# A change to a kernel

A Trainium2 kernel in raw Bass for eight cores. Each change is traced through the code before it is run; then its result is given, and at the end why.

## The inputs

From the reference program:

~~~python
kernel_name = 'mk_metaformer_d1_conv_nchw384_0df0a3'
~~~

The reference program's inputs, by name, type and shape, before any split over the cores:

~~~text
x: float32 [8, 384, 32, 32]
L0_conv_qkv_w: float32 [384, 1152]
L0_conv_qkv_b: float32 [1152]
L0_conv_proj_w: float32 [384, 384]
L0_conv_proj_b: float32 [384]
L0_conv_mlp_w1: float32 [2, 192]
L0_conv_mlp_b1: float32 [192]
L0_conv_mlp_w2: float32 [192, 8]
L0_conv_mlp_b2: float32 [8]
L0_ffn_W1: float32 [1536, 384]
L0_ffn_b1: float32 [1536]
L0_ffn_W2: float32 [384, 1536]
L0_ffn_b2: float32 [384]
~~~

## The kernel

This version passes the check below. Parts that the changes do not touch are left out, as marked.

~~~python
from contextlib import ExitStack
import concourse.bass as bass
from concourse import mybir
F32 = mybir.dt.float32
F16 = mybir.dt.float16
ALU = mybir.AluOpType
ACT = mybir.ActivationFunctionType
AX_X = mybir.AxisListType.X
P = 128
B, C, HT, WD = 8, 384, 32, 32
CORES = B
N = HT * WD
KC = C // P
HEADS = 8
D = C // HEADS
PAIRS = HEADS // 2
SEAT = P // 2
NT = N // P
RT = P // WD
HALF = N // 2
HT2 = NT // 2
MLP = max(32, C // 2)
MH = MLP // 2
FF = 4 * C
FK = FF // P
QB, QEPS = 128.0, 1e-5
CLIP = QB - QEPS
GROUPS = 5
FB = (B // GROUPS) * GROUPS
G1, G2 = FF // GROUPS, C // GROUPS
# ... lines 31 to 39 stand in the diff
QBUF = PAIRS
KEEP = 6
Z = 5
UNITS = 2 * PAIRS
QH, QL, KH, KL = range(4)
FOLD = C // 2
# ... lines 46 to 48 left out
LOTS = [[(0, r + n, c) for n in range(LOT)] for r in range(0, FK, LOT) for c in range(KC)]
LOTS += [[(1, r, c + n) for n in range(LOT // KC) for r in range(KC)] for c in range(0, FK, LOT // KC)]
SIGNS = (FK, FF // HALF * KC)
LOTS1 = sum(lot[0][0] == 0 for lot in LOTS)
LAST = UNITS - 1
# ... lines 54 to 93 left out
    sign1.4 e6.6 sign1.5 sign1.6 sign1.7 sign1.8 split e6.7 s7.1 sums6 e7.2 e7.0 lot6 parts5 e7.1 s7.4 e7.3 parts6
    e7.5 e7.4 lot7 lot8 square1.0.0 e7.6 square1.0.1 square1.0.2 e7.7 lot9 sums7 lot10 lot11 var1.0 parts7 high1.0.0
    high1.0.1 high1.0.2 fa0.0 fa1.0 square1.1.0 square1.1.1 fa2.0 square1.1.2 fa3.0 fa4.0 var1.1 fa5.0 fa6.0 fa7.0
    high1.1.0 high1.1.1 high1.1.2 fa8.0 fa9.0 fa10.0 fa11.0 fa0.1 fa1.1 fa2.1 fa3.1 fa4.1 fa5.1 fa6.1 fa7.1 fa8.1
    fa9.1 fa10.1 fa11.1""")
# ... lines 99 to 105 stand in the diff
PV_AT = {tuple(at): n for n, at in enumerate(at for kind, *at in PE_ORDER if kind == "pv")}
OUTS = [(m, f) for f in range(2) for m in range(KC)]
SHARED_OUTS = (2,)
OWN_OUTS = (0, 1, 3, 4, 5)
FINISH = (("above", 0), ("above", 1), ("both", 2), ("above", 3), ("above", 4), ("above", 5), ("below", 0), ("below", 1),
          ("below", 3), ("below", 4), ("below", 5))
PIECES = [(m, f, slice(f * HALF, (f + 1) * HALF)) for m, f in OUTS[:-1]]
PIECES += [(KC - 1, 1, slice(HALF + n * HALF // 2, HALF + (n + 1) * HALF // 2)) for n in range(2)]
# ... lines 114 to 120 stand in the diff
        if step[0] not in WITH_TILE:
            continue
        small = step in (("ot", LAST), ("rb", LAST)) or step[0] in ("mean", "var", "rstd") and step[1:] == (1, 1)
        slot = RING + count[1] % 2 if small else count[0] % RING
        places[("qk", *step[1:]) if step[0] == "qkh" else step] = (slot, uses[slot])
        uses[slot] += 1
        count[small] += 1
    return places
PLACE = ring_places()
def metaformer(nc, x, qkv_w, qkv_b, proj_w, proj_b, mlp_w1, mlp_b1, mlp_w2, mlp_b2, W1, b1, W2, b2, live_in, out):
    x_v = x.rearrange("(k p) h w -> p k (h w)", p=P)
    out_v = out.rearrange("(k p) h w -> p k (h w)", p=P)
    tab = nc.dram_tensor("tab", (HEADS, PTS), F32, kind="Internal").ap()
    es = ExitStack()
    def sbuf(name, shape, dt=F32):
        return es.enter_context(nc.sbuf_tensor(name, shape, dt))
    def sem(name):
        return es.enter_context(nc.semaphore(name))
    with es:
        program(nc, sbuf, sem, es, x_v, out_v, tab, qkv_w, qkv_b, proj_w, proj_b, mlp_w1, mlp_b1, mlp_w2, mlp_b2,
                W1, b1, W2, b2, live_in)
def program(nc, sbuf, sem, es, x_v, out_v, tab, qkv_w, qkv_b, proj_w, proj_b, mlp_w1, mlp_b1, mlp_w2, mlp_b2,
            W1, b1, W2, b2, live_in):
    ident, mean_w = (sbuf(n, [P, P]) for n in ("ident", "mean_w"))
    idh = sbuf("idh", [P, P], F16)
    pick = sbuf("pick", [P, 2])
    eps = sbuf("eps", [P, 2])
    t = sbuf("t", [P, KC, N])
    xn = sbuf("xn", [P, 2, KC, N], F16)
    bias = sbuf("bias", [P, 2, 2, ROW])
    room = sbuf("room", [P, 7680])
    qk = sbuf("qk", [P, QBUF, 4, N], F16)
    v = sbuf("v", [P, NT, HEADS, SEAT])
    zp = sbuf("zp", [P, Z, 2, HALF])
    xo = sbuf("xo", [P, PAIRS, N])
    quot = sbuf("quot", [P, HALF])
    bv = quot[:, 0:C]
    std, rstd = (sbuf(n, [P, NT]) for n in ("std", "rstd"))
# ... lines 159 to 168 stand in the diff
    mask = [sbuf(f"mask{i}", [P, rows[i], GROUPS]) for i in range(2)]
    prod = [sbuf(f"prod{i}", [P, rows[i], GROUPS]) for i in range(2)]
    part = sbuf("part", [P, FK, FOLD_TO])
    rs, rm, live = ([sbuf(f"{n}{i}", [P, rows[i]]) for i in range(2)] for n in ("rs", "rm", "live"))
    gs, gm = ([sbuf(f"{n}{i}", [P, GROUPS]) for i in range(2)] for n in ("gs", "gm"))
    def f16(flat, cols):
        return flat.bitcast(F16).rearrange("p (k n) -> p k n", n=cols)
    QKC = 2 * HEADS * SEAT
    WC = QKC + C
    wh = f16(room[:, 0:KC * WC // 2], WC)
    wl = f16(room[:, KC * WC // 2:KC * WC], WC)
    wtmp = room[:, KC * WC:KC * (WC + 3 * C)].rearrange("p (k n) -> p k n", n=3 * C)
    raw_cols, cols = FK * C, (C, FF)
    raw = [room[:, 0:raw_cols].rearrange("p (k n) -> p k n", n=n) for n in cols]
    sg = [xn[:, :, :, :].rearrange("p s k n -> p (s k n)")[:, 0:raw_cols].rearrange("p (k n) -> p k n", n=n)
          for n in cols]
    w1t = f16(room[:, raw_cols:raw_cols + KC * FF // 2], FF)
    wph, wpl = (f16(room[:, n * PAIRS * C // 2:(n + 1) * PAIRS * C // 2], C) for n in range(2))
    w2t = f16(room[:, PAIRS * C:PAIRS * C + FK * C // 2], C)
    made = bias[:, 1, :, :].rearrange("p h n -> p (h n)")
# ... lines 189 to 191 left out
    CH = 2 * HALF
    HID = 6
    hid = [(made[0:MH, c * CH:(c + 1) * CH] if c < HID else v_flat[0:MH, (c - HID) * CH:(c - HID + 1) * CH])
           .rearrange("p (a n) -> p a n", a=2) for c in range(TCH)]
    pre = [qk_flat[0:MH, c * CH:(c + 1) * CH].rearrange("p (a y x) -> p a y x", a=2, x=PITCH) for c in range(TCH)]
    tab_s = zp_flat[:, 4 * N:4 * N + 2 * HALF].rearrange("p (r n) -> p r n", r=2)
    small = made[:, HID * CH:]
    steps_y, at_y, at_x = (small[0:MH, 2 * PITCH * n:2 * PITCH * (n + 1)] for n in range(3))
    at_y, at_x = (a.rearrange("p (a n) -> p a n", a=2) for a in (at_y, at_x))
    small = small[:, 6 * PITCH:]
    w1c = small[0:MH, 0:4].rearrange("p (k a) -> p k a", a=2)
# ... lines 203 to 208 stand in the diff
    xc = [xo[:, 0:KC, :], qk_flat[:, 0:KC * N].rearrange("p (k n) -> p k n", n=N)]
    sq = [zp_flat[:, 0:KC * N].rearrange("p (k n) -> p k n", n=N),
          qk_flat[:, KC * N:2 * KC * N].rearrange("p (k n) -> p k n", n=N)]
    xs = [[zp_flat[:, KC * N + f * HALF:KC * N + (f + 1) * HALF] for f in range(2)],
          [room[:, PAIRS * C + FK * C // 2:raw_cols][:, 0:HALF]] * 2]
    fold = xn[:, :, :, :].rearrange("p s k n -> p (s k n)").bitcast(F32)[:, raw_cols // 2:raw_cols // 2 + BLOCK * FOLD]\
        .rearrange("p (k n) -> p k n", n=FOLD)
    y = bias[:, :, :, :].rearrange("p s h n -> p (s h n)")[:, 0:FK * N].rearrange("p (f k n) -> p k f n", f=2, n=HALF)
    y2 = xo
    NV = NT * HEADS * SEAT // HALF
    h = [(v_flat[:, n * HALF:(n + 1) * HALF] if n < NV else qk_flat[:, (n - NV) * HALF:(n - NV + 1) * HALF])
         .bitcast(F16).rearrange("p (s n) -> p s n", s=2) for n in range(2 * FK)]
    ring = [es.enter_context(nc.psum_tensor(f"ring{i}", [P, 2 * HALF], F32)) for i in range(RING)]
    acc = es.enter_context(nc.psum_tensor("acc", [P, 2, HALF], F32))
# ... lines 223 to 230 stand in the diff
             "t_ready", "xo_high", "xo_low", "qkb_pads", "bv_in",
             "max0", "max1", "am0", "am1", "link0", "link1",
             "s_ready0", "s_ready1", "bound", "g_ready", "hh_ready", "hl_ready", "clipped", "out_ready", "scaled",
             "shared_clipped", "shared_out", "y_part", "fb_done", "y2_ready",
             "out_done")
    S = {n: sem("s_" + n) for n in names}
    x_in = [sem(f"x_in{k}") for k in range(KC)]
    pre_ready = [sem(f"pre_ready{i}") for i in range(2)]
    raw_in = [sem(f"raw_in{i}") for i in range(2)]
    bias_in = [sem(f"bias_in{p}") for p in range(PAIRS)]
    max_in = [sem(f"max_in{i}") for i in range(2)]
    def taken(eng, tile):
        slot, c = PLACE[tile]
        eng.wait_ge(free[slot], c + 1)
        if slot >= RING and c == 0:
            eng.wait_ge(S["osb_ready"], UNITS - 1 + slot - RING)
        return tiles[slot], ready[slot]
    def filled(eng, tile):
        slot, c = PLACE[tile]
        eng.wait_ge(ready[slot], c + 1)
        return tiles[slot], free[slot]
    def read(eng, tile):
        slot, c = PLACE[tile]
        eng.wait_ge(free[slot], c + 2)
    def backwards(a):
        return bass.AP(a.tensor, a.offset + a.shape[1] - 1, [list(a.ap[0]), [-1, a.shape[1]]])
    def half(f):
        return slice(f * HALF, (f + 1) * HALF)
    def unit(u):
        return u // 2, u % 2
    def seat(hh):
        return slice(hh * SEAT, (hh + 1) * SEAT)
    def rows_of(a, at, heads, lines):
        dims = [list(d) for d in a.ap]
        return bass.AP(a.tensor, a.offset + at, [*dims[:heads], [PITCH, lines], [1, WD]])
    def image(a, heads=1):
        return a.rearrange("p (h y x) -> p h y x", h=heads, x=WD) if heads > 1 else \
            a.rearrange("p (y x) -> p y x", x=WD)
    def score_bias(u, j):
        p, f = unit(u)
        return rows_of(bias[:, p % 2, :, :], (RT * j + (HT // 2) * (1 - f)) * PITCH, 2, HT // 2)
    def max_bias(u, hh, i):
        p, f = unit(u)
        return rows_of(bias[:, p % 2, hh, :], (HT - RT - RT * (HT2 * f + i)) * PITCH, 1, HT)
    PARTS = [(k, a) for a in (0, QKC) for k in range(KC)]
    def weight_views(k, a):
        if a == 0:
            return (wtmp[:, k, 0:2 * C].rearrange("p (b d) -> p b d", d=D),
                    *(w[:, k, 0:QKC].rearrange("p (b d) -> p b d", d=SEAT)[:, :, 0:D] for w in (wh, wl)))
        return wtmp[:, k, 2 * C:], wh[:, k, a:], wl[:, k, a:]
    def remainder(eng, ops, ln, f, k, done):
        n = (2 * ln + f) * KC + k
        eng.wait_ge(S["xh_ready"], n + 1)
        ops.tensor_tensor(xn[:, 1, k, half(f)], xc[ln][:, k, half(f)], xn[:, 0, k, half(f)], ALU.subtract)\
            .then_inc(S[done], 1)
    FOLDS = FK // BLOCK * 5
    whole = [MH, 2, TDY, PITCH]
    def pre_chunk(eng, ops, c):
        eng.wait_ge(S["coord"], 7)
        ops.tensor_tensor(pre[c], at_y[:, :, c * TDY:(c + 1) * TDY].unsqueeze(3).to_broadcast(whole),
                          at_x.unsqueeze(2).to_broadcast(whole), ALU.add).then_inc(pre_ready[c % 2], 1)
    def probs(u, j):
        return zp[:, (u * NT + j) % Z, :, :]
    def lines(a):
        return a.rearrange("p h (y x) -> p h y x", x=WD)
    def probs_free(eng, u, j):
        n = u * NT + j
        if n >= Z:
            eng.wait_ge(S["pv_done"], PV_AT[divmod(n - Z, NT)] + 1)
# ... lines 300 to 307 stand in the diff
            if i < 2:
                if i == 1:
                    sp.wait_ge(S["signs"], FK)
                else:
# ... lines 312 to 318 stand in the diff
                sp.dma_start(wp[SEAT * hh:SEAT * hh + D, :, :],
                             proj_w.rearrange("(p t d) n -> t d p n", t=2, d=D)[hh]).then_inc(S["wp_in"], 16)
        with nc.allow_non_contiguous_dma(reason="biases by partition"):
            for k in range(2):
                sp.dma_start(w1c[:, k, :], mlp_w1[k].rearrange("(a p) -> p a", a=2)).then_inc(S["mlp_in"], 16)
            sp.dma_start(b1c, mlp_b1.rearrange("(a p) -> p a", a=2)).then_inc(S["mlp_in"], 16)
            for k in range(KC):
                sp.dma_start(t[:, k, :], x_v[:, k, :]).then_inc(x_in[k], 16)
            sp.wait_ge(S["pads"], 2)
            sp.dma_start(w2p[:, :, 0:HEADS], mlp_w2.rearrange("(a p) n -> p a n", a=2)).then_inc(S["mlp2_in"], 16)
            for c in range(RT):
                sp.dma_start(b2c[c * 32:c * 32 + HEADS, :], mlp_b2.rearrange("(p a) -> p a", a=1))\
# ... lines 331 to 340 stand in the diff
            for c in range(RT):
                sp.dma_start(tab.rearrange("h (r c n) -> c h r n", r=2, c=RT)[c], tab_s[c * 32:c * 32 + HEADS, :, :])\
                    .then_inc(S["tab_out"], 16)
# ... lines 344 to 354 stand in the diff
                if (u, j) not in POOLED:
                    read(sp, ("s", u, j))
            sp.wait_ge(S["pool_added"], sum(at <= (u, NT - 1) for at in POOLED))
            load_bias(sp, p, range(RT))
# ... lines 359 to 363 left out
        for i, n in enumerate(OWN_OUTS):
            m, f = OUTS[n]
            sp.wait_ge(S["out_ready"], i + 1)
            sp.dma_start(out_v[:, m, half(f)], t[:, m, half(f)]).then_inc(S["out_done"], 16)
        sp.wait_ge(S["out_done"], 16 * 2 * KC)
    @block.gpsimd
    def _(pool):
        nc.gpsimd.iota(steps_y[:, 0:PITCH], [[-1, PITCH]], base=HT - 1, channel_multiplier=0,
                       allow_small_or_imprecise_dtypes=True).then_inc(S["iotas"], 1)
        nc.gpsimd.memset(w2p, 0.0).then_inc(S["pads"], 1)
        nc.gpsimd.memset(b2c, 0.0).then_inc(S["pads"], 1)
# ... lines 375 to 381 stand in the diff
            if n:
                pool.wait_ge(S["masks"], n)
            nc.gpsimd.affine_select(out=tile, in_=tile, compare_op=op, fill=fill, base=base, pattern=pattern,
                                    channel_multiplier=step).then_inc(S["masks"], 1)
            n += 1
        def clear(tile, value=0.0):
            nonlocal n
            nc.gpsimd.memset(tile, value).then_inc(S["masks"], 1)
            n += 1
        clear(ident[:, :])
        shape(ident[:, :], 0, [[-1, P]], 1)
        clear(pick[:, :])
        shape(pick[:, :], -D, [[-SEAT, 2]], 1)
        clear(qkb_cs[:, :])
        for hh in range(2):
            shape(qkb_cs[:, PAIRS:], -D - SEAT * hh, [[0, PAIRS]], 1, CS)
        for c in range(1, TCH, 2):
            pre_chunk(pool, nc.gpsimd, c)
        for s, (k, a) in enumerate(PARTS):
# ... lines 401 to 403 left out
            pool.wait_ge(S["lifted"], 1 + s // KC)
            src, high, rest = weight_views(k, a)
            nc.gpsimd.tensor_tensor(rest, src, high, ALU.subtract).then_inc(S["wl_ready"], 1)
        pool.wait_ge(S["tab_made"], TCH)
        nc.gpsimd.memset(v[:, :, :, D:], 1.0).then_inc(S["ones"], 1)
        for i, g in enumerate((G1, G2)):
            clear(mask[i][:, :, :], 1.0)
            for base, mult in ((0, 1), (g - 1, -1)):
                shape(mask[i][:, :, :], base, [[mult * P, rows[i]], [-mult * g, GROUPS]], mult, 0.0, ALU.is_ge)
# ... lines 413 to 419 stand in the diff
                if n == FOLD_TO and i and not block:
                    pool.wait_ge(S["gsums"], 1)
                if folds:
                    pool.wait_ge(S["folded"], folds)
                to = fold[:, :, 0:n] if n > FOLD_TO else part[:, at, :]
                nc.gpsimd.tensor_tensor(to, src[:, :, 0:n], src[:, :, n:2 * n], ALU.add).then_inc(S["folded"], 1)
                src, n, folds = fold, n // 2, folds + 1
        def clear_pads():
            for j in range(NT):
                if (3, j) not in POOLED:
                    read(pool, ("s", 3, j))
# ... lines 431 to 434 left out
        def quotients_rest(u):
            p, f = unit(u)
            pool.wait_ge(S["xo_high"], u + 1)
            nc.gpsimd.tensor_tensor(xo_parts[:, p, f, 1, :], quot[:, :], xo_parts[:, p, f, 0, :], ALU.subtract)\
# ... lines 439 to 445 stand in the diff
            remainder(pool, nc.gpsimd, ln, f, k, "xl_pool")
        does = {"pads": clear_pads, "split": split_rest, "parts": quotients_rest, "s": add_bias, "fold": fold_rows,
                "rest": rest}
        for kind, *at in POOL_ORDER:
            does[kind](*at)
        for i, n in enumerate(SHARED_OUTS):
            m, f = OUTS[n]
            pool.wait_ge(S["shared_clipped"], len(SHARED_OUTS))
            nc.gpsimd.tensor_tensor(t[:, m, half(f)], t[:, m, half(f)], y2[:, m, half(f)], ALU.add)\
                .then_inc(S["shared_out"], 1)
    @block.tensor
    def _(pe):
        def table_chunk(c):
            pe.wait_ge(S["hid_ready"], c + 1)
            g = 32 * (c % RT)
            for a in range(2):
# ... lines 462 to 467 stand in the diff
            nc.tensor.matmul(buf[:, 0:HALF], mean_w[:, :], xs[ln][f], start=True, stop=True).then_inc(done, 1)
        def variances(ln, f):
            buf, done = taken(pe, ("var", ln, f))
            pe.wait_ge(S["sqs_ready"], (2 * ln + f + 1) * (KC - 1))
# ... lines 472 to 475 left out
        def spread_rstd(ln, f):
            buf, done = taken(pe, ("rstd", ln, f))
            pe.wait_ge(S["rstd_ready"], 2 * ln + f + 1)
            for i in range(HT2):
                c = f * HT2 + i
                last = nc.tensor.matmul(buf[:, i * P:(i + 1) * P], rstd[:, c:c + 1].to_broadcast([P, P]), ident[:, :],
# ... lines 482 to 487 left out
        def project_qk(s, p, f):
            buf, done = taken(pe, ("qk", s, p)) if f == 0 else (tiles[PLACE["qk", s, p][0]], ready[PLACE["qk", s, p][0]])
            at = (s * PAIRS + p) * P
            for n, (w, x_s, k) in enumerate(terms):
                if (s, p) == (0, 0) and n < KC:
                    pe.wait_ge(S["xh_ready"], f * KC + k + 1)
                elif (s, p, f) == (0, 0, 0) and n < 2 * KC:
                    pe.wait_ge(S["wl_ready"], k + 1)
# ... lines 496 to 505 left out
        def project_v(n2):
            buf, done = taken(pe, ("v", n2))
            if n2 == 0:
                pe.wait_ge(S["wl_ready"], 2 * KC)
                pe.wait_ge(S["xh_ready"], 2 * KC)
                normalised(0, 1)
            for e in range(2):
                at = (2 * n2 + e) * P
                for n, (w, s, k) in enumerate(terms):
                    last = nc.tensor.matmul(buf[:, e * HALF:e * HALF + C], xn[:, s, k, at:at + P], w[:, k, QKC:WC],
                                            start=n == 0, stop=n == len(terms) - 1)
            last.then_inc(done, 1)
        def max_scores(u, n):
            p, f = unit(u)
            i, hh = divmod(n, 2)
            if n == 0:
                pe.wait_ge(S["qh_ready"], 2 * (p + 1))
            buf, done = taken(pe, ("m", u, n))
# ... lines 524 to 528 left out
        def turn_maxima(u):
            buf, done = taken(pe, ("ct", u))
            read(pe, ("m", u, NT - 1))
            nc.tensor.transpose(buf[0:2 * HT2, 0:P], cm[:, u % 2, :], ident[:, :]).then_inc(done, 1)
# ... lines 533 to 544 left out
        def values(u, j):
# ... lines 546 to 548 left out
            if first:
                if u == 0:
                    pe.wait_ge(S["ones"], 1)
                    pe.wait_ge(S["tab_ready"], 2)
# ... lines 553 to 567 left out
        def spread_sums(u):
            buf, done = taken(pe, ("rb", u))
            read(pe, ("ot", u)) if u == LAST else pe.wait_ge(S["rc_ready"], u + 1)
# ... lines 571 to 580 left out
        def turn_lot(q):
            buf, done = taken(pe, ("lot", q))
            i = LOTS[q][0][0]
            if q in (0, LOTS1):
                pe.wait_ge(S["idh_ready"], 1)
                pe.wait_ge(S["signs"], sum(SIGNS[:i + 1]))
# ... lines 587 to 590 left out
        def project_out(step, m, f, pairs):
            buf, done = taken(pe, (step, m, f))
# ... lines 593 to 600 left out
        def project_most(m, f):
            project_out("pa", m, f, range(PAIRS - 1))
        def project_last(m, f):
            project_out("pb", m, f, range(PAIRS - 1, PAIRS))
        def first_layer(o, f):
            buf, done = taken(pe, ("fa", o, f))
            if o == f == 0:
                read(pe, ("lot", LOTS1 - 1))
# ... lines 609 to 617 left out
        def spread_max(s):
            buf, done = taken(pe, ("gam", s))
            pe.wait_ge(S[f"am{s}"], 1)
            nc.tensor.matmul(buf[:, 0:P], am1[:, s:s + 1].to_broadcast([P, P]), ident[:, :], start=True, stop=True)\
                .then_inc(done, 1)
        def second_layer(pieces):
            bufs = []
            for n in pieces:
                m, f, at = PIECES[n]
                if f == 0:
                    buf, done = taken(pe, ("fb", m))
                else:
                    buf, done = tiles[PLACE["fb", m][0]], S["fb_done"]
                if n == len(PIECES) - 1:
                    read(pe, ("fb", m))
                bufs.append((m, f, at, buf[:, bank_of(n)], done))
            for k in range(FK):
                for s in range(2):
                    pe.wait_ge(S[("hh_ready", "hl_ready")[s]], bufs[0][1] * FK + k + 1)
                    for m, f, at, buf, done in bufs:
                        src = h[f * FK + k][:, s, at.start - f * HALF:at.stop - f * HALF]
                        last = nc.tensor.matmul(buf, w2t[:, k, m * P:(m + 1) * P], src,
                                                start=k == 0 and s == 0, stop=k == FK - 1 and s == 1)
                        if k == FK - 1 and s == 1:
                            last.then_inc(done, 1)
        def keep_clock(n):
            for _ in range(n):
                nc.tensor.matmul(acc[:, 0, 0:P], mean_w[:, :], mean_w[:, :], start=True, stop=True)
        pe.wait_ge(S["consts"], 3)
# ... lines 647 to 652 stand in the diff
            variances(0, f)
        pe.wait_ge(S["masks"], 4)
        for f in range(2):
            spread_rstd(0, f)
        does = {"qkh": project_first, "qk": project_second, "v": project_v, "m": max_scores, "ct": turn_maxima, "s": scores, "pv": values,
                "ot": turn_sums, "rb": spread_sums, "gsum": group_sums, "lot": turn_lot, "pa": project_most,
                "pb": project_last, "fa": first_layer, "mean": means, "var": variances, "rstd": spread_rstd}
# ... lines 660 to 670 left out
    def _(act):
        def square(ln, f, k):
            if k < KC - 1:
                act.wait_ge(S["xc_ready"], (2 * ln + f) * (KC - 1) + k + 1)
            else:
                read(act, ("mean", ln, f))
            nc.scalar.activation(sq[ln][:, k, half(f)], xc[ln][:, k, half(f)], ACT.Square).then_inc(S["sq_ready"], 1)
        def deviation(ln, f):
            buf, done = filled(act, ("var", ln, f))
            nc.scalar.activation(std[:, f * HT2:(f + 1) * HT2], buf[:, 0:HT2], ACT.Sqrt, bias=eps[:, ln:ln + 1])\
                .then_inc(done, 1)
        def high_part(ln, f, k):
            if ln == 1 and k == 0:
                filled(act, ("lot", len(LOTS) - 1))
            if k < KC - 1:
                act.wait_ge(S["xn_ready"], (2 * ln + f) * (KC - 1) + k + 1)
            else:
                read(act, ("rstd", ln, f))
            nc.scalar.activation(xn[:, 0, k, half(f)], xc[ln][:, k, half(f)], ACT.Copy).then_inc(S["xh_ready"], 1)
        def qk_high(s, p):
# ... lines 691 to 697 stand in the diff
            buf, done = filled(act, ("ct", u))
            if u >= 2:
                act.wait_ge(max_in[u % 2], 32 * (u // 2))
            nc.scalar.activation(ct[:, u % 2, :], buf[0:2 * HT2, 0:P], ACT.Copy, scale=-1.0 / CS).then_inc(done, 1)
            p, f = unit(u)
            read(act, ("ct", u))
            for hh in range(2):
                act.dma_start(qk[SEAT * hh + D:SEAT * hh + D + 1, p, QH, half(1 - f)],
                              ct[hh * HT2:(hh + 1) * HT2, u % 2, :]).then_inc(max_in[u % 2], 16)
        def scores_out(u, j):
            buf, done = filled(act, ("s", u, j))
            probs_free(act, u, j)
            nc.scalar.activation(probs(u, j), buf[:, :].rearrange("p (h n) -> p h n", h=2), ACT.Copy).then_inc(done, 1)
        def exponentials(u, j):
            if (u, j) in POOLED:
                act.wait_ge(S["pool_added"], POOLED.index((u, j)) + 1)
            else:
                read(act, ("s", u, j))
            nc.scalar.activation(probs(u, j), probs(u, j), ACT.Exp, scale=SCALE).then_inc(S["p_ready"], 1)
        def products_out(u):
# ... lines 718 to 720 left out
            if u < LAST:
# ... lines 722 to 724 left out
                for hh in range(2):
                    row = xo[SEAT * hh + D:SEAT * hh + D + 1, p, half(f)]
                    act.dma_start(sums[:, hh, :], row.rearrange("o (t i) -> o t i", i=HT2)).then_inc(S["sums_in"], 16)
        def quotients_high(u):
            p, f = unit(u)
# ... lines 730 to 736 stand in the diff
        def split_weights():
            act.wait_ge(S["wp_lifted"], 1)
            act.wait_ge(S["signs"], sum(SIGNS))
            nc.scalar.activation(wph, wp, ACT.Copy).then_inc(S["wp_high"], 1)
        def take_signs(i, n):
            act.wait_ge(S["chain"], 5 * (i + 1))
            if i == 1 and n == 0:
                filled(act, ("lot", LOTS1 - 1))
            r, part = divmod(n, SIGNS[i] // rows[i])
            at = slice(None) if i == 0 else half(part)
            nc.scalar.activation(sg[i][:, r, at], raw[i][:, r, at], ACT.Sign, bias=rm[i][:, r:r + 1],
                                 scale=live[i][:, r:r + 1]).then_inc(S["signs"], 1)
        def lot_out(q):
            buf, done = filled(act, ("lot", q))
# ... lines 751 to 754 left out
        def first_out(o, f):
            buf, done = filled(act, ("fa", o, f))
            if o == 0:
                for j in range(NT):
# ... lines 759 to 766 stand in the diff
                nc.scalar.activation(y[:, o, f, at], buf[:, at], ACT.Identity, bias=b1s[:, o:o + 1])\
                    .then_inc(done if n == parts - 1 else S["y_part"], 1)
        def second_out(n):
            m, f, at = PIECES[n]
            if f == 0:
                buf, done = filled(act, ("fb", m))
            else:
                buf, done = tiles[PLACE["fb", m][0]], S["y2_ready"]
                act.wait_ge(S["fb_done"], n - KC + 1)
            nc.scalar.activation(y2[:, m, at], buf[:, bank_of(n)], ACT.Identity, bias=b2s[:, m:m + 1]).then_inc(done, 1)
        for s in free:
            act.sem_inc(s, 1)
        def high_weights(parts):
            for k, a in parts:
                src, high, _ = weight_views(k, a)
                nc.scalar.activation(high, src, ACT.Copy, scale=WS).then_inc(S["wh_ready"], 1)
        for c in range(TCH):
            act.wait_ge(pre_ready[c % 2], c // 2 + 1)
            nc.scalar.activation(hid[c], pre[c].rearrange("p a y x -> p a (y x)"), ACT.Gelu).then_inc(S["hid_ready"], 1)
# ... lines 786 to 788 left out
        act.wait_ge(S["tab_out"], 16 * RT)
        load_bias(act, 0, range(RT // 2, RT))
        act.wait_ge(S["wqkv_in"], 16)
# ... lines 792 to 798 left out
        act.wait_ge(S["masks"], 2)
        nc.scalar.activation(idh[:, :], ident[:, :], ACT.Copy).then_inc(S["idh_ready"], 1)
        does = {"qk": qk_high, "ct": maxima_out, "s": scores_out, "e": exponentials, "sums": products_out,
                "sign": take_signs, "lot": lot_out, "fa": first_out, "square": square, "var": deviation,
# ... lines 803 to 806 left out
        for f in range(2):
            for k in range(FK):
# ... lines 809 to 821 left out
    def _(dve):
        def channel_sum(ln, f):
            for k in range(KC):
                dve.wait_ge(x_in[k], 16) if ln == 0 else read(dve, ("pb", k, f))
                if k > 0:
# ... lines 827 to 829 left out
                    nc.vector.tensor_tensor(xs[ln][f], t[:, 0, half(f)] if k == 1 else xs[ln][f], t[:, k, half(f)],
                                            ALU.add).then_inc(S["xs_ready"], 1)
        def centred(ln, f, k):
            buf, done = filled(dve, ("mean", ln, f))
            nc.vector.tensor_tensor(xc[ln][:, k, half(f)], t[:, k, half(f)], buf[:, 0:HALF], ALU.subtract)\
                .then_inc(S["xc_ready"] if k < KC - 1 else done, 1)
        def square_sum(ln, f):
            for k in range(1, KC):
# ... lines 838 to 841 left out
                nc.vector.tensor_tensor(sq[ln][:, 0, half(f)], sq[ln][:, 0, half(f)], sq[ln][:, k, half(f)], ALU.add)\
                    .then_inc(S["sqs_ready"], 1)
        def inverse(ln, f):
            read(dve, ("var", ln, f))
            at = slice(f * HT2, (f + 1) * HT2)
            nc.vector.reciprocal(rstd[:, at], std[:, at]).then_inc(S["rstd_ready"], 1)
        def normalise(ln, f, k):
            buf, done = filled(dve, ("rstd", ln, f))
            nc.vector.tensor_tensor(xc[ln][:, k, half(f)], xc[ln][:, k, half(f)], buf[:, 0:HALF], ALU.mult)\
# ... lines 851 to 853 left out
        def qk_rest(s, p):
            buf, done = filled(dve, ("qk", s, p))
            c = s * PAIRS + p
            dve.wait_ge(S["qh_ready"], 2 * p + s + 1)
            nc.vector.scalar_tensor_tensor(out=qk[:, p, KL if s else QL, :],
                                           in0=buf[:, :] if s else backwards(buf[:, :]), scalar=qkb[:, c:c + 1],
                                           in1=qk[:, p, KH if s else QH, :], op0=ALU.add, op1=ALU.subtract)\
                .then_inc(done, 1)
        def v_out(n2):
            buf, done = filled(dve, ("v", n2))
            if n2 == 0:
                dve.wait_ge(S["bv_in"], 16)
            for e in range(2):
                last = nc.vector.scalar_tensor_tensor(out=v[:, 2 * n2 + e, :, 0:D],
                                                      in0=buf[:, e * HALF:e * HALF + C].rearrange("p (h d) -> p h d", d=D),
                                                      scalar=1.0 / WS, in1=bv.rearrange("p (h d) -> p h d", d=D),
                                                      op0=ALU.mult, op1=ALU.add)
            last.then_inc(done, 1)
        def row_max(u, n):
# ... lines 873 to 879 stand in the diff
                                           scalar=-3.0e38, op0=ALU.add, op1=ALU.max,
                                           accum_out=cm[:, u % 2, to:to + 1]).then_inc(done, 1)
        def add_bias(u, j):
            buf, done = filled(dve, ("s", u, j))
            probs_free(dve, u, j)
            nc.vector.tensor_tensor(lines(probs(u, j)), image(buf[:, :], 2), score_bias(u, j), ALU.add)\
                .then_inc(done, 1)
        def divide(u):
            p, f = unit(u)
            buf, done = filled(dve, ("rb", u))
            if u:
                dve.wait_ge(S["xo_low"], u)
            nc.vector.tensor_tensor(quot[:, :], xo[:, p, half(f)], buf[:, 0:HALF], ALU.mult).then_inc(done, 1)
        def inverse_sums(u):
# ... lines 894 to 897 left out
            buf, done = filled(dve, ("ot", u))
# ... lines 899 to 905 left out
        def row_sums(i):
            shape = [P, rows[i], GROUPS]
            dve.wait_ge(S["folded"], FOLDS * (i + 1))
            dve.wait_ge(S["masks"], 7 + 3 * (i + 1))
            link(nc.vector.tensor_reduce(out=rs[i][:, :], in_=part[:, :, :].rearrange("p (k b) n -> p k (b n)", k=rows[i]),
                                         axis=AX_X, op=ALU.add))
            link(nc.vector.tensor_tensor(prod[i][:, :, :], mask[i][:, :, :],
                                         rs[i][:, :].unsqueeze(2).to_broadcast(shape), ALU.mult))
            nc.vector.tensor_reduce(out=gs[i][:, :], in_=prod[i][:, :, :].rearrange("p k g -> p g k"), axis=AX_X,
                                    op=ALU.add).then_inc(S["gsums"], 1)
            link(nc.vector.tensor_reduce(out=live[i][:, :], in_=mask[i][:, :, :], axis=AX_X, op=ALU.add))
        def group_means(i):
            g, shape = (G1, G2)[i], [P, rows[i], GROUPS]
            buf, done = filled(dve, ("gsum", i))
            nc.vector.tensor_scalar(gm[i][:, :], buf[:, 0:GROUPS], -float(C) / (g * cols[i]), None, ALU.mult)\
                .then_inc(done, 1)
            read(dve, ("gsum", i))
            link(nc.vector.tensor_tensor(prod[i][:, :, :], mask[i][:, :, :],
                                         gm[i][:, :].unsqueeze(1).to_broadcast(shape), ALU.mult))
            link(nc.vector.tensor_reduce(out=rm[i][:, :], in_=prod[i][:, :, :], axis=AX_X, op=ALU.add))
        def residual(step, m, f):
            buf, done = filled(dve, (step, m, f))
            if step == "pa" and m == 0:
                dve.wait_ge(S["t_ready"], KC)
            if step == "pb":
                read(dve, ("pa", m, f))
            nc.vector.scalar_tensor_tensor(out=t[:, m, half(f)], in0=buf[:, 0:HALF], scalar=1.0 / WS,
                                           in1=t[:, m, half(f)], op0=ALU.mult, op1=ALU.add).then_inc(done, 1)
# ... lines 934 to 940 left out
        def scale_of(s, n):
# ... lines 942 to 944 left out
            buf, done = filled(dve, ("gam", s))
            nc.vector.tensor_reduce(out=gam[:, s:s + 1], in_=buf[:, 0:P], axis=AX_X, op=ALU.max).then_inc(done, 1)
            read(dve, ("gam", s))
            nc.vector.tensor_scalar(ge[:, s:s + 1], gam[:, s:s + 1], QEPS, 1.0 / QB, ALU.add, ALU.mult)\
# ... lines 949 to 951 left out
        def first_max(o, f):
            if (o, f) == (FK - 1, 1):
                dve.wait_ge(S["y_part"], 1)
                largest(y[:, o, f, 0:HALF // 2], 0, f * FK + o)
                read(dve, ("fa", o, f))
                largest(y[:, o, f, HALF // 2:], 0, f * FK + o + 1)
                return
            read(dve, ("fa", o, f))
            largest(y[:, o, f, :], 0, f * FK + o)
        def hidden(k, f):
            n = f * FK + k
            dve.wait_ge(S["g_ready"], n + 1)
            nc.vector.tensor_scalar(h[n][:, 0, :], y[:, k, f, :], CLIP, None, ALU.min).then_inc(S["hh_ready"], 1)
            dve.wait_ge(S["hh_ready"], n + 1)
            nc.vector.scalar_tensor_tensor(out=h[n][:, 1, :], in0=y[:, k, f, :], scalar=CLIP,
                                           in1=h[n][:, 0, :], op0=ALU.min, op1=ALU.subtract)\
                .then_inc(S["hl_ready"], 1)
        for w in (wh, wl):
            nc.vector.memset(w[:, :, 0:QKC].rearrange("p k (b d) -> p k b d", d=SEAT)[:, :, :, D:], 0.0)\
                .then_inc(S["coord"], 1)
        dve.wait_ge(S["iotas"], 1)
        nc.vector.tensor_scalar(steps_y[:, PITCH:], steps_y[:, 0:PITCH], 1.0 / (HT - 1), None, ALU.mult)\
            .then_inc(S["coord"], 1)
        dve.wait_ge(S["coord"], 3)
        dve.wait_ge(S["mlp_in"], 48)
        for a in range(2):
            nc.vector.tensor_scalar(at_y[:, a, :], steps_y[:, PITCH:], w1c[:, 0, a:a + 1], b1c[:, a:a + 1],
                                    ALU.mult, ALU.add).then_inc(S["coord"], 1)
            nc.vector.tensor_scalar(at_x[:, a, :], steps_y[:, PITCH:], w1c[:, 1, a:a + 1], None, ALU.mult)\
                .then_inc(S["coord"], 1)
        def lift(columns, parts):
            dve.wait_ge(S["wh_ready"], parts)
            nc.vector.tensor_scalar(wtmp[:, :, columns], wtmp[:, :, columns], WS, None, ALU.mult).then_inc(S["lifted"], 1)
        def table_out(r):
            dve.wait_ge(S["tab_made"], RT * (r + 1))
            nc.vector.tensor_scalar(tab_s[:, r, :], acc[:, r, :], b2c, 1.0 / SCALE, ALU.add, ALU.mult)\
                .then_inc(S["tab_ready"], 1)
# ... lines 989 to 992 left out
        dve.wait_ge(S["mlp2_in"], 16 * (RT + 1))
        for r in range(2):
            table_out(r)
        for f in range(2):
            for k in range(KC):
                centred(0, f, k)
# ... lines 999 to 1011 stand in the diff
            for k in range(1, KC):
                rest(0, f, k)
        lift(slice(2 * C, 3 * C), 2 * KC)
        def lift_weights():
            dve.wait_ge(S["wp_in"], 32)
            nc.vector.tensor_scalar(wp, wp, WS, None, ALU.mult).then_inc(S["wp_lifted"], 1)
        does = {"split": lift_weights, "qk": qk_rest, "v": v_out, "m": row_max, "s": add_bias, "ot": inverse_sums,
                "rb": divide, "gsum": group_means, "pa": residual_most, "pb": residual_last, "centre": centred,
                "norm": normalise, "rest": rest, "xs": channel_sum, "sq": square_sum, "rsum": row_sums,
                "rstd": inverse, "fa": first_max}
# ... lines 1022 to 1030 stand in the diff
        for n, (m, f, at) in enumerate(PIECES):
            if f == 0:
                read(dve, ("fb", m))
            else:
                dve.wait_ge(S["y2_ready"], n - KC + 1)
# ... lines 1036 to 1038 left out
        dve.wait_ge(S["bound"], 2)
        for step, n in FINISH:
            m, f = OUTS[n]
            tile = y2[:, m, half(f)]
            if step == "above":
                nc.vector.tensor_scalar(tile, tile, sc[:, 1:2], hi[:, 0:1], ALU.mult, ALU.min).then_inc(S["clipped"], 1)
            elif step == "below":
                dve.wait_ge(S["clipped"], OWN_OUTS.index(n) + 1)
                nc.vector.scalar_tensor_tensor(out=t[:, m, half(f)], in0=tile, scalar=lo[:, 0:1], in1=t[:, m, half(f)],
                                               op0=ALU.max, op1=ALU.add).then_inc(S["out_ready"], 1)
            else:
                dve.wait_ge(S["scaled"], SHARED_OUTS.index(n) + 1)
                nc.vector.tensor_scalar(tile, tile, hi[:, 0:1], lo[:, 0:1], ALU.min, ALU.max)\
                    .then_inc(S["shared_clipped"], 1)
_SHAPES = {"x": (C, HT, WD), "L0_conv_qkv_w": (C, 3 * C), "L0_conv_qkv_b": (3 * C,), "L0_conv_proj_w": (C, C),
           "L0_conv_proj_b": (C,), "L0_conv_mlp_w1": (2, MLP), "L0_conv_mlp_b1": (MLP,),
           "L0_conv_mlp_w2": (MLP, HEADS), "L0_conv_mlp_b2": (HEADS,), "L0_ffn_W1": (FF, C), "L0_ffn_b1": (FF,),
           "L0_ffn_W2": (C, FF), "L0_ffn_b2": (C,), "live": (1, 1)}
def build(nc):
    args = [nc.dram_tensor(name, shape, F32, kind="ExternalInput").ap() for name, shape in _SHAPES.items()]
    metaformer(nc, *args, nc.dram_tensor("out", (C, HT, WD), F32, kind="ExternalOutput").ap())
# ... lines 1060 to 1071 left out
~~~

## The check

Each version is built for the chip and then run in the instruction-level simulator with its race detector on. The run must end, and the outputs must be finite and agree with the reference within bounds. A version can fail by a data race, a semaphore race, a deadlock, NaN or inf, wrong values, a read of memory that it has not written, or a refusal by the build. The simulator fills memory that was never written with NaN and refuses most reads of bytes that still belong to an earlier tile.

## Change 1, to the kernel above

~~~diff
--- before.py
+++ after.py
@@ -31,9 +31,12 @@
 WS = 16.0
 SCALE = D ** -0.5 / (WS * WS)
 CS = 2048.0
+VECTORS = (FK, KC, KC, 16)
+ROWS = sum(VECTORS[:3]) + 8
 PITCH = 2 * HT
 PTS = 2 * HT * PITCH
 ROW = (HT + NT * RT - RT - 1) * PITCH + WD
+SEGS = (1, 4, 4, 4)
 TCH = PTS // HALF
 TDY = HALF // PITCH
 RING = 3
@@ -99,7 +102,7 @@
 POOL_ORDER = order("""
     s0.1 s0.4 s1.1 s1.4 s2.1 s2.4 s3.1 parts0 s3.4 fold0.0 fold0.1 fold0.2 s4.1 s4.4 parts1 s5.1 parts2 pads s5.4
     fold1.0 fold1.1 fold1.2 s6.1 parts3 s6.4 parts4 split s7.1 parts5 parts6 s7.4 parts7 rest1.0.0 rest1.1.0""")
-FIRST = [("mean", 0, 0), ("mean", 0, 1), ("var", 0, 0), ("var", 0, 1), ("rstd", 0, 0), ("rstd", 0, 1)]
+FIRST = [("turn",), ("mean", 0, 0), ("mean", 0, 1), ("var", 0, 0), ("var", 0, 1), ("rstd", 0, 0), ("rstd", 0, 1)]
 LATE = [("gam", 0)] + [("fb", m) for m in range(KC)] + [("gam", 1)]
 POOLED = [tuple(at) for kind, *at in POOL_ORDER if kind == "s"]
 E_AT = {tuple(at): n for n, at in enumerate(at for kind, *at in ACT_ORDER if kind == "e")}
@@ -114,7 +117,7 @@
 def bank_of(n):
     at = PIECES[n][2]
     return at if n < len(PIECES) - 1 else slice(at.start - HALF, at.stop - HALF)
-WITH_TILE = ("qkh", "v", "m", "ct", "s", "rb", "gsum", "lot", "pa", "pb", "mean", "var", "rstd", "ot", "fa", "fb", "gam")
+WITH_TILE = ("turn", "qkh", "v", "m", "ct", "s", "rb", "gsum", "lot", "pa", "pb", "mean", "var", "rstd", "ot", "fa", "fb", "gam")
 def ring_places():
     places, uses, count = {}, [0] * (RING + 2), [0, 0]
     for step in FIRST + PE_ORDER + LATE:
@@ -159,10 +162,11 @@
     cm = sbuf("cm", [P, 2, 2 * HT2])
     ct = sbuf("ct", [2 * HT2, 2, P], F16)
     rc, sums = (sbuf(n, [P, 2, HT2]) for n in ("rc", "sums"))
-    qkb, qkb_in, qkb_cs = (sbuf(n, [P, 2 * PAIRS]) for n in ("qkb", "qkb_in", "qkb_cs"))
-    pb = sbuf("pb", [P, KC])
-    b1s, b2s = sbuf("b1s", [P, FK]), sbuf("b2s", [P, KC])
-    flag, hi, lo = (sbuf(n, [P, 1]) for n in ("flag", "hi", "lo"))
+    qkb, qkb_cs = (sbuf(n, [P, 2 * PAIRS]) for n in ("qkb", "qkb_cs"))
+    cols_in = sbuf("cols_in", [P, ROWS + 1])
+    b1s, pb, b2s = (cols_in[:, at:at + n] for at, n in ((0, FK), (FK, KC), (FK + KC, KC)))
+    flag = cols_in[:, ROWS:ROWS + 1]
+    hi, lo = (sbuf(n, [P, 1]) for n in ("hi", "lo"))
     am = sbuf("am", [P, 2, 2 * FK + 1])
     am1, gam, ge, sc = (sbuf(n, [P, 2]) for n in ("am1", "gam", "ge", "sc"))
     rows = (FK, KC)
@@ -203,6 +207,9 @@
     b1c = small[0:MH, 4:6]
     b2c = small[:, 6:7]
     w2p = small[0:MH, 8:8 + 2 * 32].rearrange("p (a n) -> p a n", a=2)
+    small = small[:, 8 + 2 * 32:]
+    vectors = small[0:ROWS, 0:P]
+    live_row = small[0:1, P:P + 1]
     wp = qk_flat[:, 2 * N:2 * N + PAIRS * C].rearrange("p (k n) -> p k n", n=C)
     xo_parts = xo[:, :, :].rearrange("p a n -> p (a n)").bitcast(F16)\
         .rearrange("p (a f s n) -> p a f s n", a=PAIRS, f=2, s=2)
@@ -223,8 +230,8 @@
     tiles = [*ring, *(acc[:, f, :] for f in range(2))]
     ready = [sem(f"ready{i}") for i in range(len(tiles))]
     free = [sem(f"free{i}") for i in range(len(tiles))]
-    names = ("iotas", "pads", "consts", "masks", "mlp_in", "mlp2_in", "wqkv_in", "qkb_in_s", "late_in", "flag_in",
-             "coord", "hid_ready", "tab_ready", "tab_made", "tab_out", "lifted", "wh_ready", "wl_ready", "qkb_ready",
+    names = ("iotas", "pads", "consts", "masks", "mlp_in", "mlp2_in", "wqkv_in", "vec_in",
+             "coord", "hid_ready", "tab_ready", "tab_made", "tab_out", "lifted", "wh_ready", "wl_ready", "cols_ready",
              "pool_added", "xc_ready", "sq_ready", "xs_ready", "sqs_ready", "rstd_ready", "folded", "xn_ready",
              "xh_ready", "xl_pool", "xl_dve", "qh_ready", "ones", "p_ready", "pv_done", "osb_ready", "sums_in",
              "rc_ready", "chain", "gsums", "signs", "idh_ready", "wp_pads", "wp_in", "wp_lifted", "wp_high", "wp_low",
@@ -300,8 +307,10 @@
     block = es.enter_context(nc.Block())
     def load_bias(eng, p, parts):
         for r in parts:
-            src = bass.AP(tab.tensor, tab.offset + 2 * p * PTS + r * PITCH, [[1, WD], [PTS, 2], [1, ROW]])
-            eng.dma_start(bias[r * WD:(r + 1) * WD, p % 2, :, :], src).then_inc(bias_in[p], 16)
+            for c in range(SEGS[p]):
+                n = ROW // SEGS[p]
+                src = bass.AP(tab.tensor, tab.offset + 2 * p * PTS + r * PITCH + c * n, [[1, WD], [PTS, 2], [1, n]])
+                eng.dma_start(bias[r * WD:(r + 1) * WD, p % 2, :, c * n:(c + 1) * n], src).then_inc(bias_in[p], 16)
     @block.sync
     def _(sp):
         def load_weights(i):
@@ -312,7 +321,10 @@
                     for step in (("qk", 1, 3), ("v", NT // 2 - 1)):
                         read(sp, step)
                 sp.wait_ge(max_in[1], 32 * (2 + i))
-                sp.dma_start(raw[i], (W1, W2)[i].rearrange("(k p) n -> p k n", p=P)).then_inc(raw_in[i], 16)
+                src = (W1, W2)[i].rearrange("(k p) n -> p k n", p=P)
+                for c in range(cols[i] // C):
+                    at = slice(c * C, (c + 1) * C)
+                    sp.dma_start(raw[i][:, :, at], src[:, :, at]).then_inc(raw_in[i], 16)
                 return
             sp.wait_ge(S["wp_pads"], 1)
             for hh in range(2):
@@ -331,10 +343,13 @@
                     .then_inc(S["mlp2_in"], 16)
             sp.dma_start(wtmp, qkv_w.rearrange("(k p) n -> p k n", p=P)).then_inc(S["wqkv_in"], 16)
             sp.wait_ge(S["qkb_pads"], 1)
-            for hh in range(2):
-                at = qkv_b[hh * D:hh * D + 1]
-                sp.dma_start(qkb_in[SEAT * hh:SEAT * hh + D, :],
-                             bass.AP(at.tensor, at.offset, [[1, D], [2 * D, 2 * PAIRS]])).then_inc(S["qkb_in_s"], 16)
+            at = 0
+            for n, vector in zip(VECTORS, (b1, proj_b, b2)):
+                sp.dma_start(vectors[at:at + n, :], vector.rearrange("(k p) -> k p", p=P)).then_inc(S["vec_in"], 16)
+                at += n
+            sp.dma_start(vectors[at:at + 2 * PAIRS, :].rearrange("c (h d) -> c h d", d=SEAT)[:, :, 0:D],
+                         qkv_b[0:2 * C].rearrange("(c h d) -> c h d", h=2, d=D)).then_inc(S["vec_in"], 16)
+            sp.dma_start(live_row, live_in).then_inc(S["vec_in"], 16)
             sp.dma_start(bv, qkv_b[2 * C:3 * C].rearrange("(a n) -> a n", a=1).to_broadcast([P, C]))\
                 .then_inc(S["bv_in"], 16)
             sp.wait_ge(S["tab_ready"], 2)
@@ -344,11 +359,6 @@
             sp.wait_ge(S["tab_out"], 16 * RT)
             load_bias(sp, 0, range(RT // 2))
             load_bias(sp, 1, range(RT))
-        with nc.allow_non_contiguous_dma(reason="biases by partition"):
-            sp.dma_start(pb[:, :], proj_b.rearrange("(k p) -> p k", p=P)).then_inc(S["late_in"], 16)
-            sp.dma_start(b1s[:, :], b1.rearrange("(k p) -> p k", p=P)).then_inc(S["late_in"], 16)
-            sp.dma_start(b2s[:, :], b2.rearrange("(k p) -> p k", p=P)).then_inc(S["late_in"], 16)
-            sp.dma_start(flag[:, :], live_in.to_broadcast([P, 1])).then_inc(S["flag_in"], 16)
         def next_bias(p):
             u = 2 * p - 3
             for j in range(NT):
@@ -375,7 +385,7 @@
         nc.gpsimd.memset(mean_w[:, :], 1.0 / C).then_inc(S["consts"], 1)
         nc.gpsimd.memset(eps[:, 0:1], 1e-6).then_inc(S["consts"], 1)
         nc.gpsimd.memset(eps[:, 1:2], 1e-5).then_inc(S["consts"], 1)
-        nc.gpsimd.memset(qkb_in[:, :], 0.0).then_inc(S["qkb_pads"], 1)
+        nc.gpsimd.memset(vectors, 0.0).then_inc(S["qkb_pads"], 1)
         n = 0
         def shape(tile, base, pattern, step, fill=1.0, op=ALU.not_equal):
             nonlocal n
@@ -413,7 +423,7 @@
         folds = 0
         def fold_rows(i, block):
             nonlocal folds
-            pool.wait_ge(raw_in[i], 16)
+            pool.wait_ge(raw_in[i], 16 * cols[i] // C)
             at = slice(block * BLOCK, (block + 1) * BLOCK)
             src, n = raw[i].rearrange("p k (b n) -> p (k b) n", n=C)[:, at, :], FOLD
             while n >= FOLD_TO:
@@ -439,7 +449,7 @@
                 .then_inc(S["xo_low"], 1)
         def add_bias(u, j):
             read(pool, ("s", u, j))
-            pool.wait_ge(bias_in[u // 2], 16 * RT)
+            pool.wait_ge(bias_in[u // 2], 16 * RT * SEGS[u // 2])
             scores = lines(probs(u, j))
             nc.gpsimd.tensor_tensor(scores, scores, score_bias(u, j), ALU.add).then_inc(S["pool_added"], 1)
         def rest(ln, f, k):
@@ -462,6 +472,13 @@
                 last = nc.tensor.matmul(acc[g:g + 32, c // RT, :], w2p[:, a, :], hid[c][:, a, :], start=a == 0,
                                         stop=a == 1)
             last.then_inc(S["tab_made"], 1)
+        def turn_vectors():
+            buf, done = taken(pe, ("turn",))
+            pe.wait_ge(S["vec_in"], 80)
+            pe.wait_ge(S["masks"], 2)
+            nc.tensor.transpose(buf[:, 0:ROWS], vectors, ident[0:ROWS, 0:ROWS])
+            nc.tensor.matmul(buf[:, ROWS:ROWS + 1], live_row.to_broadcast([1, P]), ident[0:1, 0:1], start=True, stop=True)\
+                .then_inc(done, 1)
         def means(ln, f):
             buf, done = taken(pe, ("mean", ln, f))
             pe.wait_ge(S["xs_ready"], (2 * ln + f + 1) * (KC - 1))
@@ -647,6 +664,7 @@
         pe.wait_ge(S["mlp2_in"], 16 * (RT + 1))
         for c in range(TCH):
             table_chunk(c)
+        turn_vectors()
         for f in range(2):
             means(0, f)
         for f in range(2):
@@ -691,7 +709,7 @@
             buf, _ = filled(act, ("qk", s, p))
             c = s * PAIRS + p
             if (s, p) == (0, 0):
-                act.wait_ge(S["qkb_ready"], 2)
+                read(act, ("turn",))
             nc.scalar.activation(qk[:, p, KH if s else QH, :], buf[:, :] if s else backwards(buf[:, :]),
                                  ACT.Identity, bias=qkb[:, c:c + 1]).then_inc(S["qh_ready"], 1)
         def maxima_out(u):
@@ -730,7 +748,6 @@
             read(act, ("rb", u))
             nc.scalar.activation(xo_parts[:, p, f, 0, :], quot[:, :], ACT.Copy).then_inc(S["xo_high"], 1)
         def lift_image():
-            act.wait_ge(S["late_in"], 48)
             for m in range(KC):
                 nc.scalar.activation(t[:, m, :], t[:, m, :], ACT.Identity, bias=pb[:, m:m + 1])\
                     .then_inc(S["t_ready"], 1)
@@ -759,8 +776,6 @@
                     if (5 + 2 * f, j) not in POOLED:
                         read(act, ("s", 5 + 2 * f, j))
                 act.wait_ge(S["pool_added"], sum(at <= (5 + 2 * f, NT - 1) for at in POOLED))
-            if o == f == 0:
-                act.wait_ge(S["late_in"], 48)
             parts = 2 if (o, f) == (FK - 1, 1) else 1
             for n in range(parts):
                 at = slice(n * HALF // parts, (n + 1) * HALF // parts)
@@ -873,7 +888,7 @@
             p, f = unit(u)
             i, hh = divmod(n, 2)
             if f == 0 and n == 0:
-                dve.wait_ge(bias_in[p], 16 * RT)
+                dve.wait_ge(bias_in[p], 16 * RT * SEGS[p])
             buf, done = filled(dve, ("m", u, n))
             to = hh * HT2 + HT2 - 1 - i
             nc.vector.tensor_tensor_reduce(out=image(buf[:, :]), in0=image(buf[:, :]), in1=max_bias(u, hh, i), scale=1.0,
@@ -999,13 +1014,13 @@
         for f in range(2):
             square_sum(0, f)
         lift(slice(0, 2 * C), KC)
-        dve.wait_ge(S["qkb_in_s"], 32)
+        buf, done = filled(dve, ("turn",))
+        nc.vector.tensor_copy(cols_in[:, :], buf[:, 0:ROWS + 1]).then_inc(S["cols_ready"], 1)
         dve.wait_ge(S["masks"], 7)
-        nc.vector.tensor_scalar(qkb_in[:, :], qkb_in[:, :], WS, None, ALU.mult).then_inc(S["qkb_ready"], 1)
+        nc.vector.scalar_tensor_tensor(out=qkb[:, :], in0=buf[:, ROWS - 2 * PAIRS:ROWS], scalar=WS, in1=qkb_cs[:, :],
+                                       op0=ALU.mult, op1=ALU.add).then_inc(done, 1)
         for f in range(2):
             inverse(0, f)
-        dve.wait_ge(S["qkb_ready"], 1)
-        nc.vector.tensor_tensor(qkb[:, :], qkb_in[:, :], qkb_cs[:, :], ALU.add).then_inc(S["qkb_ready"], 1)
         for f in range(2):
             for k in range(KC):
                 normalise(0, f, k)
@@ -1022,9 +1037,9 @@
         for kind, *at in DVE_ORDER:
             does[kind](*at)
         scale_of(0, 2 * FK + 1)
-        dve.wait_ge(S["flag_in"], 16)
-        nc.vector.tensor_scalar(hi[:, :], flag[:, :], CLIP, None, ALU.mult).then_inc(S["bound"], 1)
-        nc.vector.tensor_scalar(lo[:, :], flag[:, :], -CLIP, None, ALU.mult).then_inc(S["bound"], 1)
+        dve.wait_ge(S["cols_ready"], 1)
+        nc.vector.tensor_scalar(hi[:, :], flag, CLIP, None, ALU.mult).then_inc(S["bound"], 1)
+        nc.vector.tensor_scalar(lo[:, :], flag, -CLIP, None, ALU.mult).then_inc(S["bound"], 1)
         for f in range(2):
             for k in range(FK):
                 hidden(k, f)
~~~

### Trace

1. Hunks in order.
- Constants: `VECTORS`, `ROWS`, `SEGS`.
- `FIRST` and `WITH_TILE` gain `("turn",)`, so every ring place moves.
- `cols_in` replaces `pb`, `b1s`, `b2s`, `flag` and `qkb_in`.
- `vectors` and `live_row` are cut from `small`.
- Semaphores `qkb_in_s`, `late_in`, `flag_in` and `qkb_ready` go; `vec_in` and `cols_ready` come.
- `load_bias` splits each load into `SEGS[p]` pieces.
- The second weight load becomes four DMAs.
- SP loads the vectors as rows; four late loads go.
- Pool clears `vectors`; the `raw_in` and `bias_in` counts change.
- PE gains `turn_vectors`, called after the table chunks.
- ACT waits on `read(act, ("turn",))`; its two `late_in` waits go.
- DVE copies the turned tile, makes `qkb`, and waits `cols_ready` before `flag`.

2. Sizes. FK is 12 and KC is 3, so `ROWS` is 12+3+3+8 = 26. `cols_in` has 27 columns: b1s 0..11, pb 12..14, b2s 15..17, qkb rows 18..25, flag 26. `VECTORS` has a fourth entry, 16, but `zip` stops at three vectors, leaving `at` = 18. `vectors[18:26]` is eight rows and `2 * PAIRS` is 8. The sizes agree.

3. Is the turned layout the old one? Row c, column 64·h+d takes `qkv_b[c*96 + h*48 + d]`; the removed AP put the same element at partition 64·hh+d, column c. The 16 pad columns per seat are zero from `nc.gpsimd.memset(vectors, 0.0)`, and SP waits `qkb_pads` 1 before any vector DMA. The stt computes buf·WS + `qkb_cs`, which is the old sum. Layout and values hold.

4. Are the PE operands legal? The transpose takes [26, 128] with `ident[0:26, 0:26]` and writes [128, 26]. The matmul takes stationary [1, 128] and moving [1, 1], writing [128, 1] at column 26 with start=True. The Trainium skill's PSUM page says such a start clears the bank's written-bits and leaves its data, so the transposed columns survive. Matmuls complete in order, so `done` on the second covers both. `vec_in` 80 is five DMAs: b1, proj_b, b2, qkv_b, live. `masks` 2 is ident's clear and shape. The operands are sound.

5. Does the new tile jam the ring? turn takes slot 0, mean(0,0) slot 1, mean(0,1) slot 2, var(0,0) slot 0 use 1. var(0,0) waits `free[0]` ≥ 2, given by the DVE stt after `square_sum` and `lift(slice(0, 2 * C), KC)`. That lift waits `wh_ready` 3 from ACT, whose order there lies in lines left out (792 to 798). If those high parts come before `deviation`, no cycle exists; the printed lines show none. `masks` 7 is clear, shape, clear, shape, clear, shape, shape on Pool, which no later step holds. Later tiles keep their distance of three, so the rotation changes slot numbers only.

6. Consumers of `cols_in`. `tensor_copy` comes before the stt on DVE, whose `done` raises `free[0]` to 2. ACT's qk_high(0,0) does `read(act, ("turn",))`, waiting for c+2 = 2. VectorE is strict FIFO by the skill, so the copy precedes that count. `lift_image` and `first_out` come after that on ACT provided `ACT_ORDER`, partly left out, puts qk 0.0 before them. DVE's `hi` and `lo` wait `cols_ready` 1.

7. Segmented loads. ROW = (32+32-4-1)·64+32 = 3808, and 3808/4 = 952 exactly. bias_in[0] gets 4·1·16 = 64 from SP and ACT together; bias_in[1] gets 4·4·16 = 256. The waits use `16 * RT * SEGS[p]`, the same totals. For raw: cols[0] = 384 gives one DMA and 16; cols[1] = 1536 gives four and 64; `16 * cols[i] // C` matches.

8. Where do `vectors` bytes lie, and who writes them next? `made = bias[:, 1, :, :]` has 2·3808 = 7616 columns. `small = made[:, HID * CH:]` starts at 6144; `small[:, 6 * PITCH:]` adds 384, giving 6528; the new cut adds 72, giving 6600. So `vectors` is columns 6600..6727 of partitions 0..25, and `live_row` column 6728 of partition 0. It fits, but it is bias slot 1, head 1, offsets 2792..2920.
`load_bias(sp, 1, range(RT))` writes `bias[r * WD:(r + 1) * WD, 1, :, ...]`. At r = 0 it writes partitions 0..31; segment c=2 covers offsets 1904..2855 and c=3 covers 2856..3807. Both segments overwrite the vectors.

9. Does anything order the turn's read before that write? SP's chain is `sp.wait_ge(S["tab_ready"], 2)`, four tab stores, `sp.wait_ge(S["tab_out"], 16 * RT)`, `load_bias(sp, 0, ...)`, `load_bias(sp, 1, ...)`. tab_ready comes from `table_out`, which waits `tab_made` at 4 and 8 (TCH = 4096/512 = 8). tab_made is raised by the last matmul of each `table_chunk`.
PE runs `for c in range(TCH): table_chunk(c)` and only then `turn_vectors()`. The transpose therefore follows the last `tab_made` increment; count 8 says nothing about the transpose.

10. Could another path order it? DVE calls `table_out(r)` before `centred`, its first printed wait on a PE tile of this part. The turn wait `filled(dve, ("turn",))` comes later still, after `square_sum` and `lift`, so tab_ready cannot carry it. `load_bias` has no wait of its own, and SP never waits for `ready` or `free` of slot 0 before these loads. Lines 989 to 992 are left out, but they precede `table_out` and hold no diff line, so no turn wait was added there.
On the other side, the turn waits for `vec_in` 80, while SP passes to `load_bias` without waiting for `vec_in`. A slow vector DMA may even land beside a bias DMA on the same bytes: the skill's DMA page says DMAs through the same engine are unordered without a completion wait. So the PE read against the DMA write, and the vector DMA write against the bias DMA write, both lack an order.

11. Was this region safe before? w2p and b2c lie in it as well. w2p is read by the chunks before `tab_made`, and b2c by `table_out` before `tab_ready`, so tab_out covered them. The vectors are the first resident read after that point. The distinction is real.

12. Weighing. Counts, layouts, operands and the ring close on the printed lines; the ACT order is partly unseen. The unordered overlap of step 9 exists on every schedule for a race detector, even though the turn would usually finish microseconds ahead of the bias load and values would come out right. The forecast is a data race on bias slot 1 between `turn_vectors` (or the vector loads) and `load_bias(sp, 1, range(RT))`. A deadlock through the left-out ACT order is a distant second.

Verdict before the run: it fails with a data race (chance of passing: 10 in 100).

### Result

The version failed with a data race.

~~~text
RaceCondition: Single-core race (core 0)
WRITE(bias) without proper synchronization with prior op READ(bias) which is PE instruction #17, but this WRITE is only synchronized with PE instructions through #16. The current op is SDMA packets on HWDGE queue of SP (qSPDynamicHW) engines 0,1,2,3,4,5,6,7,8,9,10,11,12,13,14,15 (#26 on engine 0).
Prior Instruction I-406 :  PE Matmult wait:S[s_masks]>=2 out=[dt.float32@ring0_set:[[1024, 128], [1, 26]]] in=[dt.float32@ident_set:[[128, 26], [1, 26]], dt.float32@bias_set+14216:[[15232, 26], [1, 128]]] start_tensor_calc=True stop_tensor_calc=True is_transpose=True tile_size=(32, 128) tile_position=(0, 0) 
Current Instruction I-82 :  SP DMACopy out=[dt.float32@bias_set+9520:[[15232, 32], [3808, 2], [1, 952]]] in=[dt.float32@tab_set+10096:[[1, 32], [4096, 2], [1, 952]]] queue=qSPDynamicHW mode=Copy oob_is_err=True cce_op=AluOpType.bypass single_packet=False ant_dge_precooked=True  update:S[bias_in1]+=16
~~~

## Trying a fix

Steps 8 to 10 found it: I-82 is segment c=2, r=0 of `load_bias(sp, 1, range(RT))`; PE #17 is the transpose reading `bias+14216`, and `tab_made` orders only #16. SP must wait for the turn tile's `ready`, raised by the later `live_row` matmul, before slot 1 is overwritten.

~~~diff
--- before.py
+++ after.py
@@ -359,4 +359,5 @@
             sp.wait_ge(S["tab_out"], 16 * RT)
             load_bias(sp, 0, range(RT // 2))
+            filled(sp, ("turn",))
             load_bias(sp, 1, range(RT))
         def next_bias(p):
~~~

`ready[0]` reaches 1 only after both PE reads, and PE waited for `vec_in` 80, so the vector DMAs are ordered too. Later increments of `ready[0]` come from PE after the counted one. SP issued all five vector loads earlier, and `masks` 2 and the first `free[0]` count need nothing from SP's slot-1 load, so no cycle is visible. The remaining risk is a second fault in the left-out ACT or PE lines. Chance of passing: 88 in 100.

The patched version passed the check.

The run confirms that the added wait orders the slot-1 refill after both PE reads; the patched version was not run on a chip. The patch cures the fault and gives up only the overlap of that load, and of what SP issues after it, with the turn. "SP must wait for the turn tile's `ready`" is too narrow: a wait for the tile's `free`, raised later by DVE, would also order the write.

## Why change 1 failed

The rule is that a refill of shared bytes must be ordered after every earlier read and write of them; here it lacked a wait that covers their last reader. The sharing comes from the aliasing: `small` is cut from `made`, which is `bias` slot 1. Before the change, `w2p` and `b2c` were last read before `tab_made` and `tab_ready`, and the refill rested on both.

The hazard is not only the checker's: PE and SP's DMA queue run independently, and in the failing version no semaphore holds this write until that read is done. A chip could transpose bias values in place of the vectors; how often was not measured.

The trace in hindsight. The forecast was right. Steps 8 and 9 decide the case, and both hold: the first placed the vectors in the refilled slot, the second found the chain that ends too early.

The order of vector loads against bias loads, raised in step 10, is also absent in the failing version. The patched version supplies it with the same wait, because the turn itself waits for `vec_in` 80.

Step 5 rested on left-out ACT lines and step 6 on an ACT order partly left out; the patched version, which keeps both, settles them for the check. The remark in step 12 that the turn would usually finish first is a guess, not run.

Two remarks on the ring are too broad. Step 1 says that every ring place moves, but the tiles that `ring_places` counts as small keep their slots. Step 5 says that the rotation changes slot numbers only, but use counts change too: `("var", 0, 0)` goes from the first use of slot 2 to the second use of slot 0. `PLACE` supplies both the slot and the count, so the waits follow.

To carry over. When a change parks new data in a buffer that a later DMA refills, find the last accesses to the new data and check that the refill is ordered after them, not only after the accesses to what lived there before. A reader that itself waited for the data's writes, as the turn does, covers those writes as well.
